# Known-feature packing waits, tile by tile, in a hand-synchronised DLRM interaction and MLP kernel

A Trainium2 kernel in raw Bass, reviewed for correctness before it was run.

## The reference

~~~python
import numpy as np
import jax
import jax.numpy as jnp
def _softmax(x, axis=-1):
    return jax.nn.softmax(x, axis=axis)
def _gelu(x):
    return jax.nn.gelu(x, approximate=True)
def _silu(x):
    return jax.nn.silu(x)
def _sigmoid(x):
    return jax.nn.sigmoid(x)
def _layernorm(x, axis=-1, eps=1e-05):
    m = jnp.mean(x, axis=axis, keepdims=True)
    v = jnp.var(x, axis=axis, keepdims=True)
    return (x - m) / jnp.sqrt(v + eps)
def _scatter_add(tgt, idx, src, axis=0):
    return tgt.at[idx].add(src)
def _segment_sum(src, seg, n):
    return jax.ops.segment_sum(src, seg, n)
kernel_name = 'mk_dlrm_tower_d1_rec_r8_2b502e'
def setup_inputs(seed: int=0):
    np.random.seed(seed)
    _w = jnp.asarray
    def _rec_inputs():
        import jax
        import jax.numpy as jnp
        _tk = jax.random.key(seed)
        ids = jnp.stack([jax.random.randint(jax.random.fold_in(_tk, 200 + f), (512,), 0, v, jnp.int32) for f, v in enumerate([12500, 12500, 1000, 125000, 1250, 12500, 1250, 12500, 1250, 12500, 1000, 12500, 1000, 1000, 1250, 1000, 1000, 12500, 1250, 12500, 1250, 1250, 1250, 1250, 1000, 1000])], axis=1)
        tbl_0 = 0.05 * jax.random.normal(jax.random.fold_in(_tk, 500 + 0), (12500, 128), jnp.float32)
        tbl_1 = 0.05 * jax.random.normal(jax.random.fold_in(_tk, 500 + 1), (12500, 128), jnp.float32)
        tbl_2 = 0.05 * jax.random.normal(jax.random.fold_in(_tk, 500 + 2), (1000, 128), jnp.float32)
        tbl_3 = 0.05 * jax.random.normal(jax.random.fold_in(_tk, 500 + 3), (125000, 128), jnp.float32)
        tbl_4 = 0.05 * jax.random.normal(jax.random.fold_in(_tk, 500 + 4), (1250, 128), jnp.float32)
        tbl_5 = 0.05 * jax.random.normal(jax.random.fold_in(_tk, 500 + 5), (12500, 128), jnp.float32)
        tbl_6 = 0.05 * jax.random.normal(jax.random.fold_in(_tk, 500 + 6), (1250, 128), jnp.float32)
        tbl_7 = 0.05 * jax.random.normal(jax.random.fold_in(_tk, 500 + 7), (12500, 128), jnp.float32)
        tbl_8 = 0.05 * jax.random.normal(jax.random.fold_in(_tk, 500 + 8), (1250, 128), jnp.float32)
        tbl_9 = 0.05 * jax.random.normal(jax.random.fold_in(_tk, 500 + 9), (12500, 128), jnp.float32)
        tbl_10 = 0.05 * jax.random.normal(jax.random.fold_in(_tk, 500 + 10), (1000, 128), jnp.float32)
        tbl_11 = 0.05 * jax.random.normal(jax.random.fold_in(_tk, 500 + 11), (12500, 128), jnp.float32)
        tbl_12 = 0.05 * jax.random.normal(jax.random.fold_in(_tk, 500 + 12), (1000, 128), jnp.float32)
        tbl_13 = 0.05 * jax.random.normal(jax.random.fold_in(_tk, 500 + 13), (1000, 128), jnp.float32)
        tbl_14 = 0.05 * jax.random.normal(jax.random.fold_in(_tk, 500 + 14), (1250, 128), jnp.float32)
        tbl_15 = 0.05 * jax.random.normal(jax.random.fold_in(_tk, 500 + 15), (1000, 128), jnp.float32)
        tbl_16 = 0.05 * jax.random.normal(jax.random.fold_in(_tk, 500 + 16), (1000, 128), jnp.float32)
        tbl_17 = 0.05 * jax.random.normal(jax.random.fold_in(_tk, 500 + 17), (12500, 128), jnp.float32)
        tbl_18 = 0.05 * jax.random.normal(jax.random.fold_in(_tk, 500 + 18), (1250, 128), jnp.float32)
        tbl_19 = 0.05 * jax.random.normal(jax.random.fold_in(_tk, 500 + 19), (12500, 128), jnp.float32)
        tbl_20 = 0.05 * jax.random.normal(jax.random.fold_in(_tk, 500 + 20), (1250, 128), jnp.float32)
        tbl_21 = 0.05 * jax.random.normal(jax.random.fold_in(_tk, 500 + 21), (1250, 128), jnp.float32)
        tbl_22 = 0.05 * jax.random.normal(jax.random.fold_in(_tk, 500 + 22), (1250, 128), jnp.float32)
        tbl_23 = 0.05 * jax.random.normal(jax.random.fold_in(_tk, 500 + 23), (1250, 128), jnp.float32)
        tbl_24 = 0.05 * jax.random.normal(jax.random.fold_in(_tk, 500 + 24), (1000, 128), jnp.float32)
        tbl_25 = 0.05 * jax.random.normal(jax.random.fold_in(_tk, 500 + 25), (1000, 128), jnp.float32)
        _rk = jax.random.fold_in(_tk, 7)
        r_dense_features = -0.000520686 + 1.00062 * jax.random.normal(jax.random.fold_in(_rk, 101), (512, 128), jnp.float32)
        W_top1 = 0.0405887 * jax.random.normal(jax.random.fold_in(_tk, 801), (607, 512), jnp.float32)
        W_top2 = 0.0441942 * jax.random.normal(jax.random.fold_in(_tk, 802), (512, 256), jnp.float32)
        W_top3 = 0.0625 * jax.random.normal(jax.random.fold_in(_tk, 803), (256, 1), jnp.float32)
        b_top1 = jnp.zeros((512,), jnp.float32)
        b_top2 = jnp.zeros((256,), jnp.float32)
        return (r_dense_features, ids, tbl_0, tbl_1, tbl_2, tbl_3, tbl_4, tbl_5, tbl_6, tbl_7, tbl_8, tbl_9, tbl_10, tbl_11, tbl_12, tbl_13, tbl_14, tbl_15, tbl_16, tbl_17, tbl_18, tbl_19, tbl_20, tbl_21, tbl_22, tbl_23, tbl_24, tbl_25, W_top1, b_top1, W_top2, b_top2, W_top3)
    r_dense_features, ids, tbl_0, tbl_1, tbl_2, tbl_3, tbl_4, tbl_5, tbl_6, tbl_7, tbl_8, tbl_9, tbl_10, tbl_11, tbl_12, tbl_13, tbl_14, tbl_15, tbl_16, tbl_17, tbl_18, tbl_19, tbl_20, tbl_21, tbl_22, tbl_23, tbl_24, tbl_25, W_top1, b_top1, W_top2, b_top2, W_top3 = _rec_inputs()
    def _L0_rec_setup():
        import jax, jax.numpy as jnp
        import numpy as np
        F = 26
        key = jax.random.key(seed)
        k1, k2 = jax.random.split(key)
        B, D = (2048, 128)
        dense_features = jax.random.normal(k1, (B, D), dtype=jnp.float32)
        sparse_features = jax.random.normal(k2, (B, F, D), dtype=jnp.float32)
        return {'dense_features': dense_features, 'sparse_features': sparse_features}
    _L0_rec_all = _L0_rec_setup()
    _L0_rec_in = {k: v for k, v in _L0_rec_all.items() if k in ()}
    del _L0_rec_all
    return {'r_dense_features': r_dense_features, 'ids': ids, 'tbl_0': tbl_0, 'tbl_1': tbl_1, 'tbl_2': tbl_2, 'tbl_3': tbl_3, 'tbl_4': tbl_4, 'tbl_5': tbl_5, 'tbl_6': tbl_6, 'tbl_7': tbl_7, 'tbl_8': tbl_8, 'tbl_9': tbl_9, 'tbl_10': tbl_10, 'tbl_11': tbl_11, 'tbl_12': tbl_12, 'tbl_13': tbl_13, 'tbl_14': tbl_14, 'tbl_15': tbl_15, 'tbl_16': tbl_16, 'tbl_17': tbl_17, 'tbl_18': tbl_18, 'tbl_19': tbl_19, 'tbl_20': tbl_20, 'tbl_21': tbl_21, 'tbl_22': tbl_22, 'tbl_23': tbl_23, 'tbl_24': tbl_24, 'tbl_25': tbl_25, 'W_top1': W_top1, 'b_top1': b_top1, 'W_top2': W_top2, 'b_top2': b_top2, 'W_top3': W_top3}
def reference(r_dense_features, ids, tbl_0, tbl_1, tbl_2, tbl_3, tbl_4, tbl_5, tbl_6, tbl_7, tbl_8, tbl_9, tbl_10, tbl_11, tbl_12, tbl_13, tbl_14, tbl_15, tbl_16, tbl_17, tbl_18, tbl_19, tbl_20, tbl_21, tbl_22, tbl_23, tbl_24, tbl_25, W_top1, b_top1, W_top2, b_top2, W_top3):
    import jax
    import jax.numpy as jnp
    def _L0_rec_ref(dense_features, sparse_features):
        import jax, jax.numpy as jnp
        import numpy as np
        F = 26
        B, D = dense_features.shape
        combined = jnp.concatenate((dense_features[:, None, :], sparse_features), axis=1)
        interactions = jnp.einsum('bfd,bgd->bfg', combined, combined)
        iu, ju = jnp.triu_indices(F + 1, k=1)
        interactions_flat = interactions[:, iu, ju]
        return jnp.concatenate((dense_features, interactions_flat), axis=1)
    e = jnp.stack([tbl_0[ids[:, 0]], tbl_1[ids[:, 1]], tbl_2[ids[:, 2]], tbl_3[ids[:, 3]], tbl_4[ids[:, 4]], tbl_5[ids[:, 5]], tbl_6[ids[:, 6]], tbl_7[ids[:, 7]], tbl_8[ids[:, 8]], tbl_9[ids[:, 9]], tbl_10[ids[:, 10]], tbl_11[ids[:, 11]], tbl_12[ids[:, 12]], tbl_13[ids[:, 13]], tbl_14[ids[:, 14]], tbl_15[ids[:, 15]], tbl_16[ids[:, 16]], tbl_17[ids[:, 17]], tbl_18[ids[:, 18]], tbl_19[ids[:, 19]], tbl_20[ids[:, 20]], tbl_21[ids[:, 21]], tbl_22[ids[:, 22]], tbl_23[ids[:, 23]], tbl_24[ids[:, 24]], tbl_25[ids[:, 25]]], axis=1)
    z = _L0_rec_ref(r_dense_features, e)
    z = z.reshape(z.shape[0], -1)
    h = jnp.concatenate([z, r_dense_features], axis=1)
    h = jnp.maximum(h @ W_top1 + b_top1, 0.0)
    h = jnp.maximum(h @ W_top2 + b_top2, 0.0)
    y = h @ W_top3
    return y
_drawn_inputs = setup_inputs
def setup_inputs(seed=0):
    import zlib
    import numpy as np
    out = dict(_drawn_inputs(seed))
    spreads = {'b_top1': (0.0, 0.1), 'b_top2': (0.0, 0.1)}
    factors = {}
    for name, (base, spread) in spreads.items():
        noise = np.random.default_rng([zlib.crc32(name.encode()), seed]).standard_normal(out[name].shape)
        drawn = base * np.exp(spread * noise) if base else spread * noise
        out[name] = jnp.asarray(drawn.astype(out[name].dtype))
    for name, factor in factors.items():
        out[name] = (out[name] * factor).astype(out[name].dtype)
    return out
~~~

## The kernel before

This version deadlocked:

~~~text
DeadlockException: Deadlock detected!
simulate(): machine quiescent with 31 timeline(s) still parked — deadlock:
  core 0 I-1313: parked on SemWait { wait: SyncWait { sync_type: semaphore, id: 148, ant_name: Some("s_prod"), wait_mode: sem_ge_imm, wait_value: Some(9), wait_reg: None }, receive_overhead_ns: 7 }
  core 0 I-1314: parked on DeviceAcquire { device: Engine { engine: DVE, component: WAIT_STAGE }, role: OTHER, parts: DeviceParts { mask: 65535, mode: 0 } }
  core 0 I-1316: parked on DeviceAcquire { device: Engine { engine: DVE, component: WAIT_STAGE }, role: OTHER, parts: DeviceParts { mask: 65535, mode: 0 } }
  core 0 I-1317: parked on DeviceAcquire { device: Engine { engine: DVE, component: WAIT_STAGE }, role: OTHER, parts: DeviceParts { mask: 65535, mode: 0 } }
  core 0 I-1319: parked on DeviceAcquire { device: Engine { engine: DVE, component: WAIT_STAGE }, role: OTHER, parts: DeviceParts { mask: 65535, mode: 0 } }
  core 0 I-1320: parked on DeviceAcquire { device: Engine { engine: DVE, component: WAIT_STAGE }, role: OTHER, parts: DeviceParts { mask: 65535, mode: 0 } }
  core 0 I-1322: parked on DeviceAcquire { device: Engine { engine: DVE, component: WAIT_STAGE }, role: OTHER, parts: DeviceParts { mask: 65535, mode: 0 } }
  core 0 I-1323: parked on DeviceAcquire { device: Engine { engine: DVE, component: WAIT_STAGE }, role: OTHER, parts: DeviceParts { mask: 65535, mode: 0 } }
[cut]
~~~

~~~python
from contextlib import ExitStack
import numpy as np
import concourse.bass as bass
from concourse import mybir
F32 = mybir.dt.float32
F16 = mybir.dt.float16
BF16 = mybir.dt.bfloat16
I32 = mybir.dt.int32
ALU = mybir.AluOpType
ACT = mybir.ActivationFunctionType
P = 128
BATCH = 512
D = 128
TABLES = 26
SLOTS = TABLES + 1
SLOT_PITCH = 32
HID1, HID2 = 512, 256
TILES = BATCH // P
RESIDENT = 6
GATHERED = TABLES - RESIDENT
GROUP = 4
LOAD_GROUPS = [range(f, min(f + GROUP, GATHERED)) for f in range(0, GATHERED, GROUP)]
NG = len(LOAD_GROUPS)
ROWS_PER_PART = 8
MAX_RESIDENT_ROWS = 2048
KEPT = 3
QUADS = 4
MATMULS = P // QUADS
CHUNK = 4
CHUNKS = MATMULS // CHUNK
PROD_BANKS = 5
PROD_W = QUADS * SLOTS
PROD_ROWS = (QUADS - 1) * SLOT_PITCH + SLOTS
HALF = (SLOTS - 1) // 2
ROW_PITCH = 40
K_ROWS = 9
K_PAIRS = K_ROWS * HALF
K_TILES = SLOTS // K_ROWS
AFTER_DENSE, AFTER_PAIRS, AFTER_LAYER1, AFTER_LAYER2 = range(4)
FILL = [[[0], [1], [2], [3, 4]]] * (TILES - 2) + [[[0], [1], [2], []]]
LOOKUPS = [(0, 0, 4, 0), (1, 0, 4, 1), (2, 0, 4, 0), (3, 0, 3, 1), (4, 0, 3, 0), (5, 0, 2, 1),
           (5, 2, 3, 1), (3, 3, 4, 1), (4, 3, 4, 0), (5, 3, 4, 1)]
EARLY_GROUPS = {2: [0, 1, 2, 3], 3: [4]}
AT_END = {0: 6, 1: 7}
BEFORE_GROUP = {3: 8, 4: 9}
WARM_UP = 9
B1, B2, W3, ROW_ID = 0, HID1 // P, HID1 // P + HID2 // P, HID1 // P + 2 * (HID2 // P)
N_COLS = ROW_ID + ROWS_PER_PART
def build(nc, dense_t, ids, resident_ids, resident, gathered, w1_pairs, w1_dense, w2, columns, out):
    part_rows = resident[0].shape[0] // ROWS_PER_PART
    assert all(t.shape[0] == part_rows * ROWS_PER_PART <= MAX_RESIDENT_ROWS for t in resident)
    assert part_rows <= P
    with ExitStack() as ctx:
        def sb(name, shape, dt=F32):
            return ctx.enter_context(nc.sbuf_tensor(name, shape, dt))
        def sem(name):
            return ctx.enter_context(nc.semaphore(name))
        ids_sb = sb("ids_sb", [P, TILES, GATHERED], I32)
        emb = sb("emb", [P, 2, GATHERED, D])
        ident = sb("ident", [P, P])
        table = sb("table", [part_rows, RESIDENT, ROWS_PER_PART * D])
        rest = sb("rest", [part_rows, KEPT, ROWS_PER_PART * D])
        low = sb("low", [part_rows, KEPT, ROWS_PER_PART, D], BF16)
        ids_i = sb("ids_i", [part_rows, RESIDENT, BATCH], I32)
        ids_h = sb("ids_h", [part_rows, 2, BATCH], F16)
        mask = sb("mask", [part_rows, KEPT, ROWS_PER_PART, BATCH], BF16)
        known = sb("known", [D, 1 + RESIDENT, BATCH])
        xT = sb("xT", [D, 2, MATMULS, QUADS, SLOT_PITCH])
        inter = sb("inter", [P, SLOTS, MATMULS])
        inter_s = sb("inter_s", [P, SLOTS * (ROW_PITCH + 1) + 1])
        pairs_s = sb("pairs_s", [P, K_TILES, K_PAIRS])
        pairs = sb("pairs", [P, K_TILES, P])
        w1p_sb = sb("w1p_sb", [P, K_TILES, HID1])
        w1d_sb = sb("w1d_sb", [P, 2, HID1])
        w1_sum = sb("w1_sum", [P, HID1])
        w2_sb = sb("w2_sb", [P, HID1 // P, HID2])
        col_sb = sb("col_sb", [P, N_COLS])
        h1 = sb("h1", [P, HID1 // P, P])
        h2 = sb("h2", [P, HID2 // P, P])
        first = sb("first", [1, 2])
        y_row = sb("y_row", [1, BATCH])
        bank = [ctx.enter_context(nc.psum_tensor(f"bank{i}", [P, 512], F32)) for i in range(8)]
        p_bank = bank[2:2 + PROD_BANKS]
        t_bank = [p_bank[3], p_bank[4], bank[7], bank[0], bank[1]]
        pt_bank = p_bank[0:K_TILES]
        l1_bank = [bank[0], bank[1]]
        l2_bank = [p_bank[0], p_bank[1]]
        y_bank = p_bank[2]
        s_ids = sem("s_ids")
        s_idb = [sem(f"s_idb{r}") for r in range(RESIDENT)]
        s_table = [sem(f"s_table{r}") for r in range(RESIDENT)]
        s_dense = sem("s_dense")
        s_w1p = sem("s_w1p")
        s_w1d = sem("s_w1d")
        s_w2 = sem("s_w2")
        s_col = sem("s_col")
        s_gather = [[sem(f"s_gather{b}_{g}") for g in range(NG)] for b in range(2)]
        s_first = sem("s_first")
        s_zero = sem("s_zero")
        s_ident = sem("s_ident")
        s_pad = sem("s_pad")
        s_clear = sem("s_clear")
        s_w1sum = sem("s_w1sum")
        s_idh = sem("s_idh")
        s_mask = sem("s_mask")
        s_rest = sem("s_rest")
        s_low = sem("s_low")
        s_look = sem("s_look")
        s_known = sem("s_known")
        s_tr = sem("s_tr")
        s_pack = [sem(f"s_pack{g}") for g in range(NG)]
        s_pack_end = sem("s_pack_end")
        s_pack_known = sem("s_pack_known")
        s_prod = sem("s_prod")
        s_take_dve = sem("s_take_dve")
        s_take_act = sem("s_take_act")
        s_blk = sem("s_blk")
        s_wrap = sem("s_wrap")
        s_pick_dve = sem("s_pick_dve")
        s_pick_act = sem("s_pick_act")
        s_ptr = sem("s_ptr")
        s_pair_dve = sem("s_pair_dve")
        s_pair_act = sem("s_pair_act")
        s_l1 = sem("s_l1")
        s_h1_act = sem("s_h1_act")
        s_h1_dve = sem("s_h1_dve")
        s_l2 = sem("s_l2")
        s_h2_act = sem("s_h2_act")
        s_h2_dve = sem("s_h2_dve")
        s_l3 = sem("s_l3")
        s_y = sem("s_y")
        s_out = sem("s_out")
        blocks = inter_s[:, 0:SLOTS * ROW_PITCH].rearrange("s (g f) -> s g f", f=ROW_PITCH)
        def upper_halves(words):
            return words.bitcast(BF16).rearrange("p (k d two) -> p k d two", k=ROWS_PER_PART, two=2)[:, :, :, 1]
        def by_row(words):
            return words.rearrange("p (k d) -> p k d", k=ROWS_PER_PART)
        def partners(k):
            first = (ROW_PITCH + 1) * K_ROWS * k + 1
            rows = inter_s[:, first:first + K_ROWS * (ROW_PITCH + 1)]
            return rows.rearrange("s (g f) -> s g f", g=K_ROWS)[:, :, 0:HALF]
        def picked(k):
            return pairs_s[:, k, :].rearrange("s (g f) -> s g f", g=K_ROWS)
        def slots(t, first, n):
            return xT[:, t % 2, :, :, first:first + n].rearrange("d j q f -> d q j f")
        def pack(t, g, half=None):
            n = len(LOAD_GROUPS[g])
            js = slice(0, MATMULS) if half is None else slice(half * MATMULS // 2, (half + 1) * MATMULS // 2)
            return (slots(t, 1 + RESIDENT + LOAD_GROUPS[g].start, n)[:, :, js, :],
                    t_bank[g][:, 0:n * P].rearrange("d (f q j) -> d q j f", f=n, q=QUADS)[:, :, js, :])
        def look_dst(n):
            _, first, end, b = LOOKUPS[n]
            return p_bank[b][:, 0:(end - first) * P]
        def lookups_before(t):
            return RESIDENT + sum(t > u for u in AT_END) + (len(BEFORE_GROUP) if t == TILES - 1 else 0)
        def take(c, q):
            rows = slice(32 * q, 32 * q + SLOTS)
            src = p_bank[c % PROD_BANKS][rows, 0:CHUNK * PROD_W].rearrange("p (j n) -> p j n", j=CHUNK)
            src = src[:, :, q * SLOTS:(q + 1) * SLOTS].rearrange("p j g -> p g j")
            return inter[rows, :, CHUNK * c:CHUNK * (c + 1)], src
        block = ctx.enter_context(nc.Block())
        @block.sync
        def _(sp):
            sp.dma_start(ids_sb[:], ids.rearrange("(t s) f -> s t f", s=P)).then_inc(s_ids, 16)
            for r in range(RESIDENT):
                if r >= 1:
                    sp.dma_start(ids_i[:, r, :], resident_ids[r].partition_broadcast(part_rows)).then_inc(s_idb[r], 16)
                sp.dma_start(table[:, r, :], resident[r].rearrange("(p k) d -> p (k d)", k=ROWS_PER_PART)
                             ).then_inc(s_table[r], 16)
            sp.dma_start(known[:, 0, :], dense_t).then_inc(s_dense, 16)
            sp.dma_start(w1d_sb[:], w1_dense.rearrange("(c p) n -> p c n", p=P)).then_inc(s_w1d, 16)
            sp.dma_start(w1p_sb[0:K_PAIRS], w1_pairs.rearrange("(k p) n -> p k n", p=K_PAIRS)).then_inc(s_w1p, 16)
            sp.dma_start(w2_sb[:], w2.rearrange("(c p) n -> p c n", p=P)).then_inc(s_w2, 16)
            sp.wait_ge(s_y, TILES)
            sp.dma_start(out.rearrange("b o -> o b"), y_row[:]).then_inc(s_out, 16)
            sp.wait_ge(s_out, 16)
        @block.gpsimd
        def _(pool):
            nc.gpsimd.memset(ident[:], 0.0).then_inc(s_zero, 1)
            pool.wait_ge(s_zero, 1)
            nc.gpsimd.affine_select(out=ident[:], in_=ident[:], compare_op=ALU.not_equal, fill=1.0, base=0,
                                    pattern=[[-1, P]], channel_multiplier=1).then_inc(s_ident, 1)
            for b in range(2):
                nc.gpsimd.memset(xT[:, b, :, :, SLOTS:SLOT_PITCH], 0.0).then_inc(s_pad, 1)
            pool.wait_ge(s_ids, 16)
            for t in range(TILES):
                for g in range(NG):
                    if t >= 2:
                        pool.wait_ge(s_tr, NG * (t - 2) + g + 1)
                    for f in LOAD_GROUPS[g]:
                        nc.gpsimd.indirect_dma_start(
                            out=emb[:, t % 2, f, :], out_offset=None, in_=gathered[f],
                            in_offset=bass.IndirectOffsetOnAxis(ap=ids_sb[:, t, f:f + 1], axis=0),
                        ).then_inc(s_gather[t % 2][g], 16)
        @block.tensor
        def _(pe):
            def look_up(n):
                r, first, end, b = LOOKUPS[n]
                samples = slice(first * P, end * P)
                before = [m for m in range(n) if LOOKUPS[m][3] == b]
                if before:
                    pe.wait_ge(s_known, before[-1] + 1)
                pe.wait_ge(s_table[r], 16)
                for part in range(3):
                    if part == 1:
                        pe.wait_ge(s_rest, r + 1)
                    if part == 2:
                        pe.wait_ge(s_low, r + 1)
                    src = [upper_halves(table[:, r, :]), upper_halves(rest[:, r % KEPT, :]), low[:, r % KEPT]][part]
                    for k in range(ROWS_PER_PART):
                        if part == 0:
                            pe.wait_ge(s_mask, r * ROWS_PER_PART + k + 1)
                        mm = nc.tensor.matmul(look_dst(n), src[:, k, :], mask[:, r % KEPT, k, samples],
                                              start=(part == 0 and k == 0),
                                              stop=(part == 2 and k == ROWS_PER_PART - 1))
                mm.then_inc(s_look, 1)
            def turn(t, g):
                if t >= 1 and g in (0, 1):
                    pe.wait_ge(s_take_dve, (t - 1) * CHUNKS + g + 4)
                    pe.wait_ge(s_take_act, (t - 1) * CHUNKS + g + 4)
                if t >= 1 and g in (3, 4):
                    pe.wait_ge((s_h1_act, s_h1_dve)[g - 3], t)
                pe.wait_ge(s_gather[t % 2][g], (t // 2 + 1) * 16 * len(LOAD_GROUPS[g]))
                for i, f in enumerate(LOAD_GROUPS[g]):
                    mm = nc.tensor.transpose(t_bank[g][:, i * P:(i + 1) * P],
                                             emb[:, t % 2, f, :], ident[:])
                mm.then_inc(s_tr, 1)
            def fill(t, place):
                for g in FILL[t][place] if t + 1 < TILES else ():
                    turn(t + 1, g)
            def interact(t):
                pe.wait_ge(s_pad, 2)
                pe.wait_ge(s_pack_known, t + 2)
                for g in range(NG):
                    pe.wait_ge(s_pack[g], t + 1)
                for c in range(CHUNKS):
                    if c == CHUNKS // 2:
                        pe.wait_ge(s_pack_end, t + 1)
                    if c == 1:
                        pe.wait_ge(s_known, lookups_before(t))
                    if c == 2 and t >= 1:
                        pe.wait_ge(s_y, t)
                    if c >= PROD_BANKS:
                        pe.wait_ge(s_take_dve, t * CHUNKS + c - PROD_BANKS + 1)
                        pe.wait_ge(s_take_act, t * CHUNKS + c - PROD_BANKS + 1)
                    for i in range(CHUNK):
                        x = xT[:, t % 2, c * CHUNK + i, :, :]
                        mm = nc.tensor.matmul(p_bank[c % PROD_BANKS][0:PROD_ROWS, i * PROD_W:(i + 1) * PROD_W],
                                              x.rearrange("d q f -> d (q f)")[:, 0:PROD_ROWS], x[:, :, 0:SLOTS],
                                              start=True, stop=True)
                    mm.then_inc(s_prod, 1)
            def mlp(t):
                pe.wait_ge(s_w1sum, 1)
                pe.wait_ge(s_w1p, 16)
                def layer1(n, weights, x, last):
                    return nc.tensor.matmul(l1_bank[n // 2][:, (n % 2) * P:(n % 2 + 1) * P],
                                            weights[:, n * P:(n + 1) * P], x,
                                            start=(weights is w1_sum and n % 2 == 0), stop=last,
                                            skip_group_check=True)
                for n in range(HID1 // P):
                    layer1(n, w1_sum, known[:, 0, t * P:(t + 1) * P], False)
                fill(t, AFTER_DENSE)
                for k in range(K_TILES):
                    if k == K_TILES - 1:
                        pe.wait_ge(s_pick_dve, t + 1)
                    else:
                        pe.wait_ge(s_pick_act, t * 2 + k + 1)
                    nc.tensor.transpose(pt_bank[k][0:K_PAIRS, 0:P], pairs_s[:, k, :], ident[:]).then_inc(s_ptr, 1)
                    if k == 0:
                        fill(t, AFTER_PAIRS)
                pe.wait_ge(s_pair_act, t * 2 + 1)
                for n in range(HID1 // P):
                    layer1(n, w1p_sb[0:K_PAIRS, 0, :], pairs[0:K_PAIRS, 0, :], False)
                for n in range(HID1 // P):
                    for k in range(1, K_TILES):
                        if n == 0 and k == 1:
                            pe.wait_ge(s_pair_act, t * 2 + 2)
                        elif n == 0:
                            pe.wait_ge(s_pair_dve, t + 1)
                        mm = layer1(n, w1p_sb[0:K_PAIRS, k, :], pairs[0:K_PAIRS, k, :], k == K_TILES - 1)
                    if n % 2:
                        mm.then_inc(s_l1, 1)
                fill(t, AFTER_LAYER1)
                pe.wait_ge(s_w2, 16)
                for half in range(2):
                    pe.wait_ge((s_h1_act, s_h1_dve)[half], t + 1)
                    for m in range(HID2 // P):
                        for c in (2 * half, 2 * half + 1):
                            mm = nc.tensor.matmul(l2_bank[m][:, 0:P], w2_sb[:, c, m * P:(m + 1) * P], h1[:, c, :],
                                                  start=(c == 0), stop=(c == HID1 // P - 1))
                        if half == 1:
                            mm.then_inc(s_l2, 1)
                fill(t, AFTER_LAYER2)
                for m in range(HID2 // P):
                    pe.wait_ge((s_h2_act, s_h2_dve)[m], t + 1)
                    mm = nc.tensor.matmul(y_bank[0:1, 0:P], col_sb[:, W3 + m:W3 + m + 1], h2[:, m, :],
                                          start=(m == 0), stop=(m == HID2 // P - 1))
                mm.then_inc(s_l3, 1)
            pe.wait_ge(s_ident, 1)
            for _ in range(WARM_UP):
                nc.tensor.matmul(p_bank[1][:, 0:P], ident[:], ident[:], start=True, stop=True)
            for r in range(RESIDENT):
                look_up(r)
                for g in EARLY_GROUPS.get(r, ()):
                    turn(0, g)
            for t in range(TILES):
                interact(t)
                mlp(t)
                if t + 2 == TILES:
                    for g in range(3, NG):
                        look_up(BEFORE_GROUP[g])
                        turn(t + 1, g)
                elif t + 1 < TILES:
                    look_up(AT_END[t])
        @block.vector
        def _(dve):
            def pack_group(t, g):
                dve.wait_ge(s_tr, t * NG + g + 1)
                if t >= 2:
                    dve.wait_ge(s_prod, (t - 1) * CHUNKS)
                nc.vector.tensor_copy(*pack(t, g, 0 if g == NG - 1 else None)).then_inc(s_pack[g], 1)
            def fill(t, place):
                for g in FILL[t][place] if t + 1 < TILES else ():
                    if g % 2 == 0:
                        pack_group(t + 1, g)
            nc.vector.memset(first[:], 0.0).then_inc(s_first, 1)
            nc.vector.memset(inter[:], 0.0).then_inc(s_clear, 1)
            dve.wait_ge(s_col, 16)
            for r in range(RESIDENT):
                dve.wait_ge(s_idh, r + 1)
                if r >= KEPT:
                    dve.wait_ge(s_look, r - KEPT + 1)
                for k in range(ROWS_PER_PART):
                    nc.vector.tensor_scalar(mask[:, r % KEPT, k, :], ids_h[:, r % 2, :],
                                            col_sb[0:part_rows, ROW_ID + k:ROW_ID + k + 1], None,
                                            ALU.is_equal).then_inc(s_mask, 1)
                dve.wait_ge(s_table[r], 16)
                nc.vector.tensor_tensor(by_row(rest[:, r % KEPT, :]), by_row(table[:, r, :]),
                                        upper_halves(table[:, r, :]), ALU.subtract).then_inc(s_rest, 1)
                dve.wait_ge(s_rest, r + 1)
                nc.vector.tensor_tensor(low[:, r % KEPT], by_row(rest[:, r % KEPT, :]),
                                        upper_halves(rest[:, r % KEPT, :]), ALU.subtract).then_inc(s_low, 1)
            dve.wait_ge(s_w1d, 16)
            nc.vector.tensor_tensor(w1_sum[:], w1d_sb[:, 0, :], w1d_sb[:, 1, :], ALU.add).then_inc(s_w1sum, 1)
            dve.wait_ge(s_clear, 1)
            for t in range(TILES):
                for c in range(CHUNKS):
                    dve.wait_ge(s_prod, t * CHUNKS + c + 1)
                    for q in (0, 1):
                        last = nc.vector.tensor_copy(*take(c, q))
                    last.then_inc(s_take_dve, 1)
                dve.wait_ge(s_take_dve, (t + 1) * CHUNKS)
                dve.wait_ge(s_take_act, (t + 1) * CHUNKS)
                if t >= 1:
                    dve.wait_ge(s_pick_act, t * 2)
                for rows in (slice(0, K_ROWS), slice(K_ROWS, SLOTS)):
                    nc.vector.transpose(blocks[:, rows, 0:MATMULS], inter[:, rows, :]).then_inc(s_blk, 1)
                dve.wait_ge(s_blk, 2 * t + 2)
                nc.vector.tensor_copy(blocks[:, SLOTS - HALF:SLOTS, SLOTS:SLOTS + HALF],
                                      blocks[:, SLOTS - HALF:SLOTS, 0:HALF]).then_inc(s_wrap, 1)
                dve.wait_ge(s_wrap, t + 1)
                nc.vector.tensor_copy(picked(2), partners(2)).then_inc(s_pick_dve, 1)
                fill(t, AFTER_DENSE)
                dve.wait_ge(s_ptr, t * K_TILES + 3)
                nc.vector.tensor_copy(pairs[0:K_PAIRS, 2, :], pt_bank[2][0:K_PAIRS, 0:P]).then_inc(s_pair_dve, 1)
                dve.wait_ge(s_l1, t * 2 + 2)
                for n in (2, 3):
                    last = nc.vector.tensor_scalar(h1[:, n, :], l1_bank[1][:, (n - 2) * P:(n - 1) * P],
                                                   col_sb[:, B1 + n:B1 + n + 1], 0.0, ALU.add, ALU.max)
                last.then_inc(s_h1_dve, 1)
                fill(t, AFTER_LAYER1)
                dve.wait_ge(s_l2, t * 2 + 2)
                nc.vector.tensor_scalar(h2[:, 1, :], l2_bank[1][:, 0:P], col_sb[:, B2 + 1:B2 + 2], 0.0,
                                        ALU.add, ALU.max).then_inc(s_h2_dve, 1)
                fill(t, AFTER_LAYER2)
                if t + 2 == TILES:
                    pack_group(t + 1, NG - 1)
        @block.scalar
        def _(act):
            def pack_group(t, g):
                act.wait_ge(s_tr, t * NG + g + 1)
                if t >= 2:
                    act.wait_ge(s_prod, (t - 1) * CHUNKS)
                if g == NG - 1:
                    nc.scalar.copy(*pack(t, g, 1)).then_inc(s_pack_end, 1)
                else:
                    nc.scalar.copy(*pack(t, g)).then_inc(s_pack[g], 1)
            def fill(t, place):
                for g in FILL[t][place] if t + 1 < TILES else ():
                    if g % 2 == 1 or g == NG - 1:
                        pack_group(t + 1, g)
            def pack_known(t, n):
                act.wait_ge(s_known, RESIDENT - 1 if t == 0 else lookups_before(t))
                if t >= 2:
                    act.wait_ge(s_prod, (t - 1) * CHUNKS)
                nc.scalar.copy(slots(t, 0, n),
                               known[:, 0:n, t * P:(t + 1) * P].rearrange("d f (q j) -> d q j f", q=QUADS)
                               ).then_inc(s_pack_known, 1)
            def keep(n):
                r, first, end, _ = LOOKUPS[n]
                act.wait_ge(s_look, n + 1)
                nc.scalar.copy(known[:, 1 + r, first * P:end * P], look_dst(n)).then_inc(s_known, 1)
            act.dma_start(ids_i[:, 0, :], resident_ids[0].partition_broadcast(part_rows)).then_inc(s_idb[0], 16)
            act.dma_start(col_sb[:], columns).then_inc(s_col, 16)
            act.wait_ge(s_first, 1)
            nc.scalar.activation(first[0:1, 1:2], first[0:1, 0:1], ACT.Relu)
            for r in range(RESIDENT):
                act.wait_ge(s_idb[r], 16)
                if r >= 2:
                    act.wait_ge(s_mask, (r - 1) * ROWS_PER_PART)
                nc.scalar.copy(ids_h[:, r % 2, :], ids_i[:, r, :]).then_inc(s_idh, 1)
                if 2 <= r < RESIDENT - 1:
                    keep(r - 2)
            for r in range(RESIDENT - 3, RESIDENT - 1):
                for g in EARLY_GROUPS.get(r - 1, ()):
                    act.wait_ge(s_tr, g + 1)
                    nc.scalar.copy(*pack(0, g, 0 if g == NG - 1 else None)).then_inc(s_pack[g], 1)
                    if g == NG - 1:
                        nc.scalar.copy(*pack(0, g, 1)).then_inc(s_pack_end, 1)
                keep(r)
            act.wait_ge(s_dense, 16)
            pack_known(0, RESIDENT)
            act.wait_ge(s_look, RESIDENT)
            nc.scalar.copy(slots(0, RESIDENT, 1), look_dst(RESIDENT - 1)[:, 0:P].rearrange(
                "d (f q j) -> d q j f", f=1, q=QUADS)).then_inc(s_pack_known, 1)
            keep(RESIDENT - 1)
            for t in range(TILES):
                if t == 0:
                    act.wait_ge(s_clear, 1)
                else:
                    act.wait_ge(s_blk, 2 * t)
                for c in range(CHUNKS):
                    act.wait_ge(s_prod, t * CHUNKS + c + 1)
                    for q in (2, 3):
                        last = nc.scalar.copy(*take(c, q))
                    last.then_inc(s_take_act, 1)
                for k in (0, 1):
                    if k == 0:
                        act.wait_ge(s_blk, 2 * t + 1)
                    else:
                        act.wait_ge(s_wrap, t + 1)
                    nc.scalar.copy(picked(k), partners(k)).then_inc(s_pick_act, 1)
                    act.wait_ge(s_ptr, t * K_TILES + k + 1)
                    nc.scalar.copy(pairs[0:K_PAIRS, k, :], pt_bank[k][0:K_PAIRS, 0:P]).then_inc(s_pair_act, 1)
                fill(t, AFTER_PAIRS)
                act.wait_ge(s_l1, t * 2 + 1)
                for n in (0, 1):
                    last = nc.scalar.activation(h1[:, n, :], l1_bank[0][:, n * P:(n + 1) * P], ACT.Relu,
                                                bias=col_sb[:, B1 + n:B1 + n + 1])
                last.then_inc(s_h1_act, 1)
                if t + 2 < TILES:
                    pack_known(t + 1, 1 + RESIDENT)
                act.wait_ge(s_l2, t * 2 + 1)
                nc.scalar.activation(h2[:, 0, :], l2_bank[0][:, 0:P], ACT.Relu,
                                     bias=col_sb[:, B2:B2 + 1]).then_inc(s_h2_act, 1)
                fill(t, AFTER_LAYER2)
                act.wait_ge(s_l3, t + 1)
                nc.scalar.copy(y_row[0:1, t * P:(t + 1) * P], y_bank[0:1, 0:P]).then_inc(s_y, 1)
                if t + 2 == TILES:
                    keep(BEFORE_GROUP[3])
                    pack_group(t + 1, 3)
                    keep(BEFORE_GROUP[4])
                    pack_known(t + 1, 1 + RESIDENT)
                    pack_group(t + 1, 4)
                elif t + 1 < TILES:
                    keep(AT_END[t])
def kernel(**inputs):
    import concourse.bacc as bacc
    from concourse.bass_utils import run_bass_kernel_spmd
    tables = [np.asarray(inputs[f"tbl_{f}"]) for f in range(TABLES)]
    by_size = sorted(range(TABLES), key=lambda f: tables[f].shape[0])
    small = sorted(by_size[:RESIDENT])
    large = sorted(by_size[RESIDENT:])
    feature = [0] + [f + 1 for f in small + large]
    row_of = {}
    for a in range(SLOTS):
        for b in range(a + 1, SLOTS):
            row_of[a, b] = D + len(row_of)
    order = []
    for g in range(SLOTS):
        for k in range(1, HALF + 1):
            a, b = feature[g], feature[(g + k) % SLOTS]
            order.append(row_of[min(a, b), max(a, b)])
    w1 = np.asarray(inputs["W_top1"])
    last = w1.shape[0] - D
    ids = np.asarray(inputs["ids"])
    columns = [np.asarray(inputs[name]).reshape(-1, P).T for name in ("b_top1", "b_top2", "W_top3")]
    row_id = np.arange(P * ROWS_PER_PART, dtype=np.float32).reshape(P, ROWS_PER_PART)
    arrays = {
        "dense_t": np.asarray(inputs["r_dense_features"]).T,
        "ids": ids[:, large],
        "resident_ids": ids[:, small].T,
        **{f"tbl_{f}": tables[f] for f in range(TABLES)},
        "w1_pairs": w1[order],
        "w1_dense": np.concatenate([w1[:D], w1[last:]]),
        "w2": inputs["W_top2"],
        "columns": np.concatenate(columns + [row_id], axis=1),
    }
    nc = bacc.Bacc("TRN2", target_bir_lowering=False, num_devices=1)
    sent, aps = {}, {}
    for name, a in arrays.items():
        a = np.ascontiguousarray(a)
        sent[f"in_{name}"] = a
        aps[name] = nc.dram_tensor(f"in_{name}", a.shape, mybir.dt.from_np(a.dtype), kind="ExternalInput").ap()
    out = nc.dram_tensor("out_y", (BATCH, 1), F32, kind="ExternalOutput").ap()
    build(nc, aps["dense_t"], aps["ids"], aps["resident_ids"], [aps[f"tbl_{f}"] for f in small],
          [aps[f"tbl_{f}"] for f in large], aps["w1_pairs"], aps["w1_dense"], aps["w2"], aps["columns"], out)
    r = run_bass_kernel_spmd(nc, [sent], core_ids=[0])
    return r.results[0]["out_y"]
~~~

## The change

The kernel computes a DLRM tower for four tiles of 128 samples. Six small tables are looked up by one-hot matmuls, twenty are gathered by indirect DMA, pair products are formed on TensorE, and a three-layer MLP follows. Some lookups are deferred and slotted between tiles. The change adds `lookups_for(t)`, so that packing the known features of tile t waits only for lookups that cover that tile. `lookups_before(t)` stays as the guard on reuse of the PSUM bank.

~~~diff
--- before.py
+++ after.py
@@ -150,8 +150,10 @@
                     t_bank[g][:, 0:n * P].rearrange("d (f q j) -> d q j f", f=n, q=QUADS)[:, :, js, :])
         def look_dst(n):
             _, first, end, b = LOOKUPS[n]
             return p_bank[b][:, 0:(end - first) * P]
+        def lookups_for(t):
+            return max(n + 1 for n, (_, first, end, _) in enumerate(LOOKUPS) if first <= t < end)
         def lookups_before(t):
             return RESIDENT + sum(t > u for u in AT_END) + (len(BEFORE_GROUP) if t == TILES - 1 else 0)
         def take(c, q):
             rows = slice(32 * q, 32 * q + SLOTS)
@@ -389,9 +391,9 @@
                 for g in FILL[t][place] if t + 1 < TILES else ():
                     if g % 2 == 1 or g == NG - 1:
                         pack_group(t + 1, g)
             def pack_known(t, n):
-                act.wait_ge(s_known, RESIDENT - 1 if t == 0 else lookups_before(t))
+                act.wait_ge(s_known, RESIDENT - 1 if t == 0 else lookups_for(t))
                 if t >= 2:
                     act.wait_ge(s_prod, (t - 1) * CHUNKS)
                 nc.scalar.copy(slots(t, 0, n),
                                known[:, 0:n, t * P:(t + 1) * P].rearrange("d f (q j) -> d q j f", q=QUADS)
~~~

## The check

The check is the build for the chip, then a run in the instruction-level simulator with its race detector on. The run must end, and the outputs must be finite and agree with the reference within bounds. The ways it can end:

A. it passes
B. a data race: two accesses to the same memory (SBUF, PSUM or DRAM) that nothing orders, a PSUM bank conflict among them
C. a semaphore race: a wait that different increments can meet, or an increment or clear that is not ordered with a wait and can change what the wait sees
D. deadlock or hang: instructions wait on each other for ever, whether the build finds the cycle, the simulator stops, or the run times out
E. NaN or inf turns up in an output or on the way
F. wrong values: finite, but they differ from the reference by more than the check allows
G. a read of memory that was never written or still holds another tile's data, or an access out of bounds
H. the build refuses the kernel: no space, an operand or instruction that the hardware rules do not allow, or a check of the builder such as low-precision accumulation
I. the chip stops the program with an error

## The review, before the run

**The old cycle.** In trip t=0 ScalarE runs `pack_known(1, ...)` before `keep(AT_END[0])`. The old wait was `lookups_before(1)` = 7, but the seventh increment of `s_known` comes from that later `keep(6)` on the same engine. VectorE parked at `s_prod` >= 9 fits this.

**New values.** `lookups_for` gives 6, 6, 7, 10 for t = 0..3.
- Tile 1 needs lookups 0-5, and all six keeps precede the tile loop.
- Tile 2 needs lookup 6 for table 5, kept at the end of trip 0. `pack_known(2)` runs in trip 1.
- Tile 3 needs lookups 7, 8, 9. `pack_known(3)` follows `keep(9)` in trip 2, when the count is 10.

`keep(7)` writes columns 3P:4P of `known`, while `pack_known(2)` reads 2P:3P. The lower wait therefore exposes no unwritten data.

**Remaining waits.**
- `s_pack_known` needs t+2 = 2, 3, 4, 5. Increments are two before the loop, then one in each of trips 0, 1, 2.
- `s_look` and `s_known` run in order 0..9 on PE and ScalarE.
- `s_tr` is 5t+g+1, in order. At the end of trip 2, PE runs `look_up(8)`, `turn(3,3)`, `look_up(9)`, `turn(3,4)`. ScalarE consumes `s_look` 9, `s_tr` 19, `s_look` 10, `s_tr` 20. `look_up(9)` needs `s_known` >= 8, already met by `keep(7)`. No cycle.
- `s_pack[g]` and `s_pack_end` each rise once per tile. `s_pack[0]`, `[2]` and `[4]` change from ScalarE to VectorE after tile 0, ordered through PE's wait and `s_tr`.

**PSUM reuse.**
- p_bank[0] (bank 2): lookup 8 follows the `s_h2_act` wait, and `interact(3)` chunk 0 follows `s_pack_known` >= 5, hence `keep(8)`.
- p_bank[1] (bank 3): lookups 6, 7, 9 follow `s_h2_dve`. Chunk 1 still waits on `lookups_before(t)` = 6, 7, 8, 10.
- Bank 4: chunk 2 waits on `s_y`.
- Banks 5 and 6: `turn` waits for takes 8(t-1)+4 and +5, and `interact` waits on `s_pack`.
- Banks 0 and 1: layer 1 starts after all packs, and turns 3 and 4 wait on `s_h1_act` and `s_h1_dve`. Only n=0 and n=2 start a bank; n=1 and n=3 find cleared bits and overwrite.

**SBUF reuse.**
- `xT`: packs for t >= 2 wait on `s_prod` >= 8(t-1), the end of `interact(t-2)`.
- `emb`: gathers wait on `s_tr` of tile t-2.
- `inter` is ordered by `s_blk`. `inter_s` is ordered by `s_pick_act`, and for VectorE's own pick through `s_pick_dve` and `s_ptr`.
- `mask`, `rest` and `low` slots 0..2 finally hold tables 3, 4, 5, exactly those that lookups 6-9 reread.
- ScalarE reads biases without waiting on `s_col`, but its `s_mask` waits carry VectorE's `s_col` wait.

**Layout and numerics.** Sample order is q*32+j in both packs and after the 32x32 transposes. `partners` starts row g at 41g+1, and row 26 ends at 1079, inside the wrapped columns. Ids below 1000 are exact in fp16, and the three bf16 parts rebuild fp32. The two dense weight blocks are summed correctly.

**Least trusted place.** The last group is packed by two engines: `pack(t, g, 0 if g == NG - 1 else None)` on VectorE and `pack(t, g, 1)` on ScalarE. Both read bank 1 on all 128 partitions, differ only in columns, and both wait on the same `s_tr` value. Nothing orders them, and in trips 0 and 1 they may start almost together.

The Trainium skill's PSUM page says concurrent reads by two engines of one bank and quadrant also collide on silicon. The earlier run never reached ScalarE's half, because ScalarE was stuck before it. These are two reads with no overlapping write, so an ordinary race rule would not report them. A detector that counts read pairs per bank would. The `take` copies share a bank too, but in different quadrants.

A 62%, B 24%, C 2%, D 4%, E 1%, F 4%, G 1%, H 1%, I 1%.

Forecast: A.

## The result

The version failed with a data race.

~~~text
PsumBankConflict: PSUM bank conflict (core 0): Activation READ(bank1) and the earlier DVE READ(bank1) both use PSUM bank 1, partitions 0-31, and nothing orders them: the earlier instruction is DVE instruction #90 and engine Activation is only synchronized with DVE instructions through #87. Two engines may not access one 2048-byte PSUM bank within the same 32-partition quadrant at the same time, reads included and whether or not their bytes overlap (here partitions 0-127 on DVE and 0-127 on Activation): the bank is one single-ported RAM per partition and the hardware does not arbitrate. On trn2 the NEFF runs to completion and NRT reports TRAINIUM_NC_ERROR_TYPE_PSUM_COLLISION (NRT_EXEC_COMPLETED_WITH_ERR, code 1004), a colliding read can return corrupted data and a colliding Activation or DVE write is mostly dropped; measured for every pairing of a PE write, an Activation read or write and a DVE read or write in one block, clean across quadrants and across banks. Order the two with a semaphore wait, or put them on different banks. (neuron-cc's scheduler fences such pairs, in a pass concourse does not run; Tile serializes the accesses to each PSUM bank.)
Prior Instruction I-1311 : DVE TensorCopy wait:S[s_tr]>=10 out=[dt.float32@xT_set+4119:[[8192, 128], [32, 4], [128, 16], [1, 4]]] in=[dt.float32@bank1_set:[[512, 128], [32, 4], [1, 16], [128, 4]]]  update:S[s_pack4]++1
Current Instruction I-1545 : ACT TensorCopy wait:S[s_tr]>=10 out=[dt.float32@xT_set+6167:[[8192, 128], [32, 4], [128, 16], [1, 4]]] in=[dt.float32@bank1_set+16:[[512, 128], [32, 4], [1, 16], [128, 4]]]  update:S[s_pack_end]++1
~~~

## The repair

A later version passed the same check. Against the failing version:

~~~diff
--- before.py
+++ after.py
@@ -320,7 +320,11 @@
                 dve.wait_ge(s_tr, t * NG + g + 1)
                 if t >= 2:
                     dve.wait_ge(s_prod, (t - 1) * CHUNKS)
-                nc.vector.tensor_copy(*pack(t, g, 0 if g == NG - 1 else None)).then_inc(s_pack[g], 1)
+                if g < NG - 1:
+                    nc.vector.tensor_copy(*pack(t, g)).then_inc(s_pack[g], 1)
+                else:
+                    nc.vector.tensor_copy(*pack(t, g, 0)).then_inc(s_pack[g], 1)
+                    nc.vector.tensor_copy(*pack(t, g, 1)).then_inc(s_pack_end, 1)
             def fill(t, place):
                 for g in FILL[t][place] if t + 1 < TILES else ():
                     if g % 2 == 0:
@@ -383,13 +387,10 @@
                 act.wait_ge(s_tr, t * NG + g + 1)
                 if t >= 2:
                     act.wait_ge(s_prod, (t - 1) * CHUNKS)
-                if g == NG - 1:
-                    nc.scalar.copy(*pack(t, g, 1)).then_inc(s_pack_end, 1)
-                else:
-                    nc.scalar.copy(*pack(t, g)).then_inc(s_pack[g], 1)
+                nc.scalar.copy(*pack(t, g)).then_inc(s_pack[g], 1)
             def fill(t, place):
                 for g in FILL[t][place] if t + 1 < TILES else ():
-                    if g % 2 == 1 or g == NG - 1:
+                    if g % 2 == 1:
                         pack_group(t + 1, g)
             def pack_known(t, n):
                 act.wait_ge(s_known, RESIDENT - 1 if t == 0 else lookups_for(t))
@@ -463,7 +464,6 @@
                     pack_group(t + 1, 3)
                     keep(BEFORE_GROUP[4])
                     pack_known(t + 1, 1 + RESIDENT)
-                    pack_group(t + 1, 4)
                 elif t + 1 < TILES:
                     keep(AT_END[t])
 def kernel(**inputs):
~~~

## Which parts matter

Each of these was run through the same check:

- only the part of the repair at lines 323 to 323 (from `nc.vector.tensor_copy(*pack(t, g, 0 if g == NG - 1 else None)).then_in`) of the failing version: failed with a data race, as before
- only the part of the repair at lines 386 to 392 (from `if g == NG - 1:`) of the failing version: deadlocked ("DeadlockException: Deadlock detected! / simulate(): machine quiescent with 41 timeline(s) still parked — deadlock: /   core 0 I-1325: parked on SemWait { wait: SyncWait { sync_type: semaphore, id: 148, ant_name: Some("s_prod"), wait_mode: sem_ge_imm, wait_value: Some(13), wait_reg: None }, receive_overhead_ns: 7 }")
- only the part of the repair at lines 466 to 466 (from `pack_group(t + 1, 4)`) of the failing version: failed with a data race, as before
- the repair without its part at lines 323 to 323 (from `nc.vector.tensor_copy(*pack(t, g, 0 if g == NG - 1 else None)).then_in`) of the failing version: deadlocked ("DeadlockException: Deadlock detected! / simulate(): machine quiescent with 41 timeline(s) still parked — deadlock: /   core 0 I-1325: parked on SemWait { wait: SyncWait { sync_type: semaphore, id: 148, ant_name: Some("s_prod"), wait_mode: sem_ge_imm, wait_value: Some(13), wait_reg: None }, receive_overhead_ns: 7 }")
- the repair without its part at lines 386 to 392 (from `if g == NG - 1:`) of the failing version: failed with a data race, as before
- the repair without its part at lines 466 to 466 (from `pack_group(t + 1, 4)`) of the failing version: failed with a data race ("PsumBankConflict: PSUM bank conflict (core 0): DVE READ(bank1) and the earlier Activation READ(bank1) both use PSUM bank 1, partitions 0-31, and nothing orders them: the earlier instruction is Activation instruction #109 and engine DVE is only synchronized with Activation instructions through #103. Two engines may not access one 2048-byte PSUM bank within the same 32-partition quadrant at the same time, reads included and whether or not their bytes overlap (here partitions 0-127 on Activation and 0-127 on DVE): the bank is one single-ported RAM per parti")

## Why

**The pair.** Group 4 (`NG - 1`) is transposed into `t_bank[4]`, which is `bank[1]`. From tile 1 on, two engines empty it. VectorE runs `nc.vector.tensor_copy(*pack(t, g, 0 if g == NG - 1 else None)).then_inc(s_pack[g], 1)`. ScalarE runs `nc.scalar.copy(*pack(t, g, 1)).then_inc(s_pack_end, 1)`. The halves differ only in columns (`js`), so both read bank 1 on all 128 partitions. Each waits on `s_tr` for PE, and neither waits for the other.

**The message.** `wait:S[s_tr]>=10` is t*NG+g+1 with t=1, g=4. The outputs agree: 4096 (buffer 1) + 23 (slot 1+6+16) = 4119, and 16*128 further is 6167, the second half.

VectorE instructions count out as follows.
- Two memsets, 6*(8+2) for the tables, and `w1_sum` make 63.
- In trip 0, 16 takes, two transposes, the wrap and `picked(2)` reach 83.
- Pack 0 is 84, `pairs` 85, `h1` 86 and 87, pack 2 is 88, `h2` 89, and pack 4 of tile 1 is 90.

ScalarE knows VectorE only through #87, because PE waited on `s_h1_dve` before it incremented `s_l2` and the tenth `s_tr`. #90 is three instructions later. Tile 0 could not show this, since ScalarE packed both halves of its group 4.

**Role of the change.** `lookups_for` did not create the pair. In the older version ScalarE stopped in trip 0 at `pack_known(1, ...)`, which stands before `fill(t, AFTER_LAYER2)`, so its half was never issued. The deadlock hid the conflict. The passing version keeps `lookups_for`.

**The repair.** It gives every group 4 after tile 0 to VectorE alone, which posts both `s_pack[4]` and `s_pack_end`. Two engines no longer read bank 1 side by side there, so it is a cure and does not merely quiet the check. The runs show that all three parts are needed.
- Line 323 supplies the second half and the `s_pack_end` increments. Alone it leaves ScalarE's read, and the race stays. Without it, nothing raises `s_pack_end` past 1. PE's `pe.wait_ge(s_pack_end, t + 1)` stands in `interact(1)` before chunk 4 and needs 2. `s_prod` therefore stops at 8+4 = 12, and the take loop's later wait for 13 is never met, as printed.
- Lines 386 to 392 remove ScalarE's half in trips 0 and 1. Without them the race remains. By reading, the narrowed test `if g % 2 == 1:` does the work, and the simplified body is tidying. These were not run apart.
- Line 466 removes ScalarE's group 4 of tile 3, in trip 2. Without it the tool names Activation #109, with VectorE synchronized through #103. Counting ScalarE's two DMA starts, #103 is `h2` of trip 2 and #109 is that `pack_group(t + 1, 4)`.

A smaller alternative would keep the split and put `act.wait_ge(s_pack[g], t + 1)` before ScalarE's half. The counts fit, since `s_pack[4]` reaches t+1 after VectorE's half of tile t. Not run.

**Not settled.** The failing version stopped at its first conflict, so the group 4 packs of tiles 2 and 3 were not reached in it. The code gives them the same pair. No run shows how far the two reads overlap in time.

## On a chip

Yes, if the two reads overlap in time: the Trainium skill's PSUM page reports ScalarE reads against VectorE reads of one bank and quadrant raising `PSUM_COLLISION` with status 1004, with wrong data for colliding readers, even on disjoint columns. The tool message says the same. Whether these two copies overlap on a chip is not shown: no run on a chip is printed, and ScalarE packs group 3 first.

## The review in hindsight

The review named the exact pair, the bank and the missing order, and saw that the earlier deadlock had hidden ScalarE's half. It still chose A, with B at 24%.

The step that went wrong is resting the forecast on "These are two reads with no overlapping write, so an ordinary race rule would not report them." The sentence is true of a byte-overlap rule, and the review went on to say that a detector counting read pairs per bank would report them. The fault was to let the byte rule weigh more, two sentences from the PSUM rule it had just cited, which makes reads against reads a fault, and although the check's outcome B counts "a PSUM bank conflict among them". The same review cleared the `take` copies because they sit in different quadrants. Applied evenly, that test condemns `pack(t, g, 0)` against `pack(t, g, 1)`: same bank, partitions 0 to 127 on both sides, no wait between engines. That was enough before any run.

It said of trips 0 and 1 that the two "may start almost together", and did not name the third place. The end of trip 2 holds another such pair: VectorE's `pack_group(t + 1, NG - 1)` and ScalarE's `pack_group(t + 1, 4)`. The repair run without line 466 raced on bank 1, and the count leads to that pair.

## What to carry to other kernels

When one PSUM tile is emptied by two engines, compare bank and 32-partition quadrant, not bytes: two reads of disjoint columns in one bank and quadrant still need an order. A shared wait on the producer orders each reader after the producer and says nothing about the readers between themselves. When a change removes a deadlock, review the code behind the old stopping point as if it were new, because the deadlocked run did not reach it. When work moves to one engine, move its semaphore increments with it and find every call site, as the partial repairs show.
